# A change to a kernel

A Trainium2 kernel in raw Bass. Each change is traced through the code before it is run; then its result is given, and at the end why.

## The inputs

From the reference program:

~~~python
kernel_name = 'mk_seq_postln_d1_jaxref_r4_8599d7'
~~~

The reference program's inputs, by name, type and shape:

~~~text
L0_attn_x: float32 [8, 1024, 256]
L0_attn_wq: float32 [256, 64]
L0_attn_bq: float32 [64]
L0_attn_wk: float32 [256, 64]
L0_attn_bk: float32 [64]
L0_attn_wv: float32 [256, 64]
L0_attn_bv: float32 [64]
L0_attn_wo: float32 [64, 256]
L0_attn_bo: float32 [256]
L0_ffn_wqkv: float32 [2, 256, 1536]
L0_ffn_q_scale: float32 [2, 64]
L0_ffn_k_scale: float32 [2, 64]
L0_ffn_wo: float32 [2, 512, 256]
L0_ffn_ln_g: float32 [2, 256]
L0_ffn_ln_b: float32 [2, 256]
L0_ffn_w1: float32 [2, 256, 1364]
L0_ffn_b1: float32 [2, 1364]
L0_ffn_w2: float32 [2, 682, 256]
L0_ffn_b2: float32 [2, 256]
~~~

## The kernel

This version passes the check below. Parts that the changes do not touch are left out, as marked.

~~~python
from contextlib import ExitStack
import concourse.bass as bass
from concourse import mybir
ALU = mybir.AluOpType
ACT = mybir.ActivationFunctionType
AX = mybir.AxisListType
F32 = mybir.dt.float32
F32R = mybir.dt.float32r
P = 128
B = 8
S = 1024
NW = S // P
E = 256
KE = E // P
D = 64
H = 8
INNER = H * D
DEPTH = 2
HID = E * 4 * 2 // 3
HF = HID // P
HR = HID - HF * P
W1C = 2 * HF + 1
GR = 64
EPS = 1e-5
NORM_FLOOR = 1e-24
BIG = 3e38
MASK1 = 1e11
MASK2 = 1e24
O_QKV, O_WO = 0, KE * 3 * INNER
O_W1 = O_WO + (INNER // P) * E
O_W2 = O_W1 + KE * W1C * P
NWC = O_W2 + (HF + 1) * E
WCH = DEPTH * NWC // B
TABW = NW * 4 * D
ROWS = S + 1
PB1 = W1C
NPAR = E + 2 * KE + PB1
def post_norm_block(nc, x, wqk, wv, wo0, bqk, bvo, w_all, b2, par, tab_base, tab_scale, masks, cmask, eye, zrow, out):
    x_d = nc.dram_tensor("x_rows", [(DEPTH * B) * ROWS, E], F32).ap()
    mid_d = nc.dram_tensor("mid_rows", [B * ROWS, P], F32).ap()
    wh_d = nc.dram_tensor("w_high", [P, DEPTH * NWC], F32).ap()
    wl_d = nc.dram_tensor("w_low", [P, DEPTH * NWC], F32).ap()
    tab_d = nc.dram_tensor("rope_tables", [P, DEPTH * TABW], F32).ap()
# ... lines 44 to 46 left out
def need(engine, semaphore, value):
    if not isinstance(value, int) or value > 0:
        engine.wait_ge(semaphore, value)
def three_pass(pe, out, lhs, rhs, start, stop):
    (lh, ll), (rh, rl) = lhs, rhs
    pe.matmul(out, lh, rh, start=start, stop=False)
    pe.matmul(out, lh, rl, start=False, stop=False)
    return pe.matmul(out, ll, rh, start=False, stop=stop)
def attention_phase(nc, x, wqk, wv, wo0, bqk, bvo, w_all, tab_base, tab_scale, cmask, eye, zrow,
                    x_d, mid_d, wh_d, wl_d, tab_d):
    with ExitStack() as ctx:
        def sb(name, shape, dt=F32):
            return ctx.enter_context(nc.sbuf_tensor(name, shape, dt))
        def ps(name, shape):
            return ctx.enter_context(nc.psum_tensor(name, shape, F32))
        def sem(name):
            return ctx.enter_context(nc.semaphore(name))
# ... lines 64 to 97 left out
        py = ps("a_py", [P, 512])
        x_in = [sem("a_x_in0"), sem("a_x_in1")]
        consts_in, raw_in = sem("a_consts_in"), sem("a_raw_in")
        x1_out = [sem("a_x1_out0"), sem("a_x1_out1")]
# ... lines 102 to 116 left out
        CONSTS = 16 * (8 + DEPTH)
        def evacs(j):
            return (j + 1 + 3) // 4
        before = [sum(evacs(m) for m in range(j)) for j in range(NW + 1)]
        PER = before[NW]
        @block.sync
        def _(sp):
            sp.dma_start(ident[:], eye).then_inc(consts_in, 16)
            sp.dma_start(wqk_s[:], wqk).then_inc(consts_in, 16)
            sp.dma_start(x_nat[:, 0], x[0:S, :].rearrange("(t p) e -> p t e", p=P)).then_inc(x_in[0], 16)
            sp.dma_start(wv_s[:], wv).then_inc(consts_in, 16)
            sp.dma_start(wo_s[:], wo0).then_inc(consts_in, 16)
            sp.dma_start(bqk_s[:], bqk).then_inc(consts_in, 16)
            sp.dma_start(bvo_s[:], bvo.partition_broadcast(P)).then_inc(consts_in, 16)
            sp.dma_start(cm[:], cmask).then_inc(consts_in, 16)
            sp.dma_start(tab[:], tab_base).then_inc(consts_in, 16)
            for layer in range(DEPTH):
                sp.dma_start(tsc[:, layer], tab_scale[layer].partition_broadcast(P)).then_inc(consts_in, 16)
            sp.dma_start(x_d.rearrange("(b r) e -> b r e", r=ROWS)[:, 0, :], zrow).then_inc(zero_out, 16)
            sp.dma_start(mid_d.rearrange("(b r) e -> b r e", r=ROWS)[:, 0, :], zrow[0:B, 0:P]).then_inc(zero_out, 16)
            def batch(i, parity, more):
                b, nxt = 2 * i + parity, 1 - parity
                if more:
                    need(sp, p_xT, b * (NW // 2))
                    need(sp, s_xbo, b)
                    sp.dma_start(x_nat[:, nxt], x[bass.ds((b + 1) * S, S), :].rearrange("(t p) e -> p t e", p=P))\
                        .then_inc(x_in[nxt], 16)
                need(sp, s_rawl, b)
                sp.dma_start(raw[:], w_all[:, bass.ds(b * WCH, WCH)]).then_inc(raw_in, 16)
                for j in range(NW):
                    if j == 4:
                        sp.wait_ge(s_rawh, b + 1)
                        sp.dma_start(wh_d[:, bass.ds(b * WCH, WCH)], raw_h[:].bitcast(F32)).then_inc(w_out, 16)
                        sp.wait_ge(s_rawl, b + 1)
                        sp.dma_start(wl_d[:, bass.ds(b * WCH, WCH)], raw_l[:].bitcast(F32)).then_inc(w_out, 16)
                    sp.wait_ge(x1_done, NW * b + j + 1)
                    sp.dma_start(x_d[bass.ds(b * ROWS + 1 + j * P, P), :], x1[:, j % 2]).then_inc(x1_out[j % 2], 16)
            with sp.Fori(0, B // 2 - 1) as i:
                batch(i, 0, True)
                batch(i, 1, True)
            batch(B // 2 - 1, 0, True)
            batch(B // 2 - 1, 1, False)
            sp.wait_ge(s_tab, 1)
            sp.dma_start(tab_d, tabs[:]).then_inc(tab_out, 16)
            for j in range(2):
                sp.wait_ge(x1_out[j], 16 * B * NW // 2)
            sp.wait_ge(w_out, 32 * B)
            sp.wait_ge(tab_out, 16)
            sp.wait_ge(zero_out, 32)
        @block.gpsimd
        def _(pool):
            pool.memset(half[:], -0.5).then_inc(s_half, 1)
            pool.wait_ge(s_half, 1)
            pool.wait_ge(consts_in, CONSTS)
            for layer in range(DEPTH):
                ins = pool.tensor_tensor(tabs[:, layer], tab[:],
                                         tsc[:, layer].unsqueeze(1).to_broadcast([P, NW, 4 * D]), ALU.mult)
            ins.then_inc(s_tab, 1)
            with pool.Fori(0, B // 2) as i:
                for par_ in range(2):
                    b = 2 * i + par_
                    pool.wait_ge(x_in[par_], 16 * i + 16)
                    pool.wait_ge(y_done, NW * b)
                    pool.tensor_tensor(x_bo[:], x_nat[:, par_],
                                       bvo_s[:, D:D + E].unsqueeze(1).to_broadcast([P, NW, E]), ALU.add)\
                        .then_inc(s_xbo, 1)
                    for j in range(NW):
                        pool.wait_ge(s_ve, NW * b + j + 1)
                        pool.tensor_tensor(rstd[:, j:j + 1], mv[:, j, 1:2], half[:], ALU.pow).then_inc(s_rstd, 1)
                        if j == 1:
                            pool.wait_ge(s_rawh, b + 1)
                            pool.wait_ge(w_out, 32 * b)
                            pool.tensor_tensor(raw_l[:], raw[:], raw_h[:].bitcast(F32), ALU.subtract)\
                                .then_inc(s_rawl, 1)
        @block.scalar
        def _(act):
            act.wait_ge(consts_in, CONSTS)
            act.activation(wqk_h[:], wqk_s[:], ACT.Copy).then_inc(s_ws, 1)
            act.activation(wv_h[:], wv_s[:], ACT.Copy).then_inc(s_ws, 1)
            with act.Fori(0, B // 2) as i:
                for par_ in range(2):
                    b = 2 * i + par_
                    for n in range(NW // 2):
                        act.wait_ge(p_xT, b * (NW // 2) + n + 1)
                        if n == 0:
                            act.wait_ge(p_v, b)
                        act.activation(xT_h[:, :, n * 256:(n + 1) * 256],
                                       turn[n % 2][:].rearrange("p (k t) -> p k t", k=KE), ACT.Copy).then_inc(h_xT, 1)
                    for n in range(2):
                        act.wait_ge(q_done, 2 * b + n + 1)
                        act.activation(kT[:, n * 512:(n + 1) * 512], score[0][D:2 * D, n * 512:(n + 1) * 512],
                                       ACT.Identity, bias=bqk_s[D:2 * D, 0:1]).then_inc(k_done, 1)
                    for j in range(NW):
                        nk = j + 1
                        act.wait_ge(s_low, NW * b + j + 1)
                        act.activation(prob[:, j % 2, 0:nk * P], prob[:, j % 2, 0:nk * P], ACT.Exp,
                                       bias=low[:, j:j + 1], scale=-1.0, accum_out=rsum[:, j:j + 1]).then_inc(s_exp, 1)
                        for n in range(evacs(j)):
                            c0, c1 = 4 * n, min(4 * n + 4, nk)
                            act.wait_ge(p_pT, PER * b + before[j] + n + 1)
                            act.activation(pT[:, j % 2, c0:c1, :],
                                           turn[(before[j] + n) % 2][:, 0:(c1 - c0) * P].rearrange("p (c t) -> p c t", t=P),
                                           ACT.Copy).then_inc(pT_done, 1)
                        if j == 0:
                            act.wait_ge(raw_in, 16 * b + 16)
                            act.wait_ge(w_out, 32 * b)
                            act.activation(raw_h[:], raw[:], ACT.Copy).then_inc(s_rawh, 1)
# ... lines 224 to 291 left out
        def _(pe):
            pe.wait_ge(consts_in, CONSTS)
            with pe.Fori(0, B // 2) as i:
                for par_ in range(2):
                    b = 2 * i + par_
                    pe.wait_ge(x_in[par_], 16 * i + 16)
                    for n in range(NW // 2):
                        if n == 0:
# ... lines 300 to 324 left out
                    pe.wait_ge(k_done, 2 * b + 2)
                    def scores(j):
                        nk = j + 1
                        if j >= 2:
                            pe.wait_ge(s_low, NW * b + j - 1)
                        for c in range(0, nk * P, 512):
                            w = min(512, nk * P - c)
                            ins = pe.matmul(score[j % 2][:, c:c + w], qT[:, j * P:(j + 1) * P], kT[:, c:c + w],
                                            start=True, stop=True)
                        ins.then_inc(p_s, 1)
                    def turn_probs(j):
                        nk = j + 1
                        pe.wait_ge(s_exp, NW * b + j + 1)
                        for n in range(evacs(j)):
                            m = before[j] + n
                            if m >= 2:
                                pe.wait_ge(pT_done, PER * b + m - 1)
                            for c in range(4 * n, min(4 * n + 4, nk)):
                                ins = pe.transpose(turn[m % 2][:, (c - 4 * n) * P:(c - 4 * n + 1) * P],
                                                   prob[:, j % 2, c * P:(c + 1) * P], ident[:])
                            ins.then_inc(p_pT, 1)
                    def values(j):
                        pe.wait_ge(pT_done, PER * b + before[j + 1])
                        if j == 0:
                            pe.wait_ge(v_done, b + 1)
                        else:
                            pe.wait_ge(z_done, NW * b + j)
                        for c in range(j + 1):
                            ins = pe.matmul(pz[:, 0:D], pT[:, j % 2, c, :], v[:, c, :], start=c == 0, stop=c == j)
                        ins.then_inc(p_z, 1)
# ... lines 355 to 358 left out
                    def project(j):
                        pe.wait_ge(zT_done, NW * b + j + 1)
                        pe.matmul(py[:, 0:E], zT[:, j % 2], wo_s[:], start=True, stop=True).then_inc(p_y, 1)
                    scores(0)
                    for j in range(NW):
                        if j + 1 < NW:
                            scores(j + 1)
                        if j >= 1:
                            turn_z(j - 1)
                        turn_probs(j)
                        if j >= 1:
                            project(j - 1)
                        values(j)
                    turn_z(NW - 1)
                    project(NW - 1)
class Tile:
# ... lines 375 to 379 left out
    def done(self, per, more=0):
        return per * NW * self.i + per * self.off + more
    def slot(self, ring):
        return self.off % ring
    def uses(self, ring, more=0):
        return NW // ring * self.i + self.off // ring + more
    def is_number(self, n):
        return isinstance(self.i, int) and NW * self.i + self.off == n
TILES = DEPTH * B * NW
LAYER = B * NW
LAG_MAX = 5
class Step:
    def __init__(self, i, w, layer=None):
        self.i, self.w, self.layer = i, w, layer
        self.even = w % 2 == 0
    def tile(self, lag):
        off = self.w - lag
        if isinstance(self.i, int):
            g = NW * self.i + off
            return Tile(self.i, off, g // LAYER) if 0 <= g < TILES else None
        return Tile(self.i, off, self.layer)
def all_steps(engine, step, peel_last=False):
    last = DEPTH * B - (1 if peel_last else 0)
    for w in range(NW):
        step(Step(0, w))
    with engine.Fori(1, B) as i:
        for w in range(NW):
            step(Step(i, w, 0))
    for w in range(NW):
        step(Step(B, w))
    with engine.Fori(B + 1, last) as i:
        for w in range(NW):
            step(Step(i, w, 1))
    if peel_last:
        for w in range(NW):
            step(Step(last, w))
    for w in range(LAG_MAX):
        step(Step(DEPTH * B, w))
def layers_phase(nc, b2, par, masks, eye, x_d, mid_d, wh_d, wl_d, tab_d, out):
    with ExitStack() as ctx:
        def sb(name, shape, dt=F32):
            return ctx.enter_context(nc.sbuf_tensor(name, shape, dt))
        def ps(name, shape):
            return ctx.enter_context(nc.psum_tensor(name, shape, F32))
        def sem(name):
            return ctx.enter_context(nc.semaphore(name))
# ... lines 426 to 473 left out
        tab_in = sem("tab_in")
        x_in = [sem(f"x_in{n}") for n in range(4)]
        x1_in = [sem(f"x1_in{n}") for n in range(2)]
        mid_out = [sem(f"mid_out{n}") for n in range(2)]
        shifted_in = [sem(f"shifted_in{n}") for n in range(2)]
        x_out = [sem(f"x_out{n}") for n in range(2)]
        out_out = [sem(f"out_out{n}") for n in range(2)]
        pe_qT, pe_kT, pe_xT, pe_oT, pe_hT = (sem(f"pe_{n}_turned") for n in ("q", "k", "x", "o", "h"))
        pe_q, pe_k, pe_v = (sem(f"pe_{n}_product") for n in ("q", "k", "v"))
        pe_s, pe_pT, pe_pv = sem("pe_scores"), sem("pe_p_turned"), sem("pe_values")
        pe_wo, pe_w1, pe_w2 = sem("pe_wo"), sem("pe_w1"), sem("pe_w2")
        act_qT, act_kT, act_xT, act_oT, act_hT = (sem(f"act_{n}T_h") for n in ("q", "k", "x", "o", "h"))
        act_sq = [sem("act_q_squares"), sem("act_k_squares")]
        act_v, act_exp, act_pT = sem("act_v"), sem("act_exp"), sem("act_pT")
        act_gelu, act_gT = sem("act_gelu"), sem("act_gT_h")
        dve_qT, dve_kT, dve_xT, dve_oT, dve_hT = (sem(f"dve_{n}T_l") for n in ("q", "k", "x", "o", "h"))
        dve_least, dve_qr, dve_kr = sem("dve_least"), sem("dve_q_rope"), sem("dve_k_rope")
        dve_ss = [sem("dve_q_norms_sq"), sem("dve_k_norms_sq")]
        dve_rinv, dve_o, dve_mid = sem("dve_rinv"), sem("dve_o"), sem("dve_mid")
        dve_mv, dve_hn, dve_hv = sem("dve_mean_var"), sem("dve_h_norm"), sem("dve_hT")
        dve_gt, dve_gT = sem("dve_gated"), sem("dve_gT_l")
        dve_x, dve_fmv, dve_out = sem("dve_x_new"), sem("dve_f_mean_var"), sem("dve_out")
# ... lines 496 to 502 left out
        CONSTS = 16 * (3 + DEPTH)
# ... lines 504 to 511 left out
        def key_columns(t):
            own = t.slot(2)
            return slice(own * P, own * P + P) if t.first else slice(0, 2 * P)
        def pair_done(t, per, more=0):
            return per * (NW // 2) * t.i + per * (t.off // 2) + more
        @block.sync
        def _(sp):
# ... lines 519 to 526 left out
            def load_x(t):
                row = t.batch * ROWS + 1 + t.window * P
                n = t.slot(4)
                sp.dma_start(x_sb[:, n, 0:E], x_d[bass.ds(row, P), :]).then_inc(x_in[n], 16)
                sp.dma_start(x_sb[:, n, E:E + P], x_d[bass.ds(row - 1, P), P:E]).then_inc(x_in[n], 16)
            sp.dma_start(ident[:], eye).then_inc(consts_in, 16)
            load_x(Tile(0, 0, 0))
# ... lines 534 to 543 left out
            def step(st_):
                if st_.i is not None and isinstance(st_.i, int) and st_.i == B:
                    if st_.w == 0:
                        sp.wait_ge(pe_v, LAYER)
                        load_weights("qkv", 1)
                        sp.wait_ge(dve_qr, LAYER)
                        load_tables(1)
                    if st_.w == 2:
                        sp.wait_ge(pe_wo, LAYER)
                        load_weights("wo", 1)
                    if st_.w == 4:
                        sp.wait_ge(pe_w1, (HF + 1) * LAYER // 2)
                        load_weights("w1", 1)
                    if st_.w == 5:
                        sp.wait_ge(pe_w2, LAYER)
                        load_weights("w2", 1)
                t = st_.tile(1)
                if t and t.layer == 1:
                    need(sp, pool_res, t.done(1, -1))
                    row = (t.batch - B) * ROWS + 1 + t.window * P
                    sp.dma_start(x1[:, t.slot(2)], x_d[bass.ds(row, P), :]).then_inc(x1_in[t.slot(2)], 16)
                t = st_.tile(3)
                if t:
                    need(sp, mid_out[t.slot(2)], 16 * t.uses(2, 1))
                    prev = Tile(t.i, t.off - 1, t.layer)
                    need(sp, mid_out[prev.slot(2)], 16 * prev.uses(2, 1))
                    row = mid_row(t) - 1
                    sp.dma_start(shifted[:, t.slot(2)], mid_d[bass.ds(row, P), :]).then_inc(shifted_in[t.slot(2)], 16)
                t = st_.tile(5)
                if t and t.layer == 0:
                    sp.wait_ge(dve_x, t.done(1, 1))
                    row = (t.batch + B) * ROWS + 1 + t.window * P
                    sp.dma_start(x_d[bass.ds(row, P), :], xf[:, t.slot(2)]).then_inc(x_out[t.slot(2)], 16)
                t = st_.tile(2)
                if t:
                    sp.wait_ge(dve_mid, t.done(1, 1))
                    sp.dma_start(mid_d[bass.ds(mid_row(t), P), :], mid[:, t.slot(2), P:E])\
                        .then_inc(mid_out[t.slot(2)], 16)
                t = st_.tile(-2)
                if t:
                    need(sp, dve_mid, t.done(1, -3))
                    if t.layer == 1:
                        for back in (0, 1):
                            src = Tile(t.i - B, t.off - back, 0)
                            need(sp, x_out[src.slot(2)], 16 * src.uses(2, 1))
                    load_x(t)
                t = st_.tile(5)
                if t and t.layer == 1:
                    sp.wait_ge(dve_out, t.done(1, 1 - LAYER))
                    row = (t.batch - B) * S + t.window * P
                    sp.dma_start(out[bass.ds(row, P), :], fo[:, t.slot(2)]).then_inc(out_out[t.slot(2)], 16)
            def mid_row(t):
                return (t.batch - t.layer * B) * ROWS + 1 + t.window * P
            all_steps(sp, step, peel_last=True)
            for n in range(2):
                sp.wait_ge(out_out[n], 16 * LAYER // 2)
# ... lines 600 to 602 left out
        def _(pool):
            pool.memset(half[:], -0.5)
            pool.memset(eps[:], EPS).then_inc(pool_half, 1)
            pool.wait_ge(pool_half, 1)
            pool.wait_ge(consts_in, CONSTS)
            def step(st_):
                t = st_.tile(5)
                if t and t.layer == 1:
                    n = t.slot(2)
                    pool.wait_ge(dve_fmv, t.done(1, 1 - LAYER))
                    pool.tensor_tensor(fve[:, n:n + 1], fmv[:, n, 1:2], eps[:, 0:1], ALU.add).then_inc(pool_fve, 1)
                    pool.wait_ge(pool_fve, t.done(1, 1 - LAYER))
                    pool.tensor_tensor(frstd[:, n:n + 1], fve[:, n:n + 1], half[:, 0:1], ALU.pow).then_inc(pool_frstd, 1)
                t = st_.tile(3)
                if t:
                    n = t.slot(2)
                    pool.wait_ge(dve_mv, t.done(1, 1))
                    pool.tensor_tensor(ve[:, n:n + 1], mv[:, n, 1:2], eps[:, 0:1], ALU.add).then_inc(pool_ve, 1)
                    pool.wait_ge(pool_ve, t.done(1, 1))
                    pool.tensor_tensor(rstd[:, n:n + 1], ve[:, n:n + 1], half[:, 0:1], ALU.pow).then_inc(pool_rstd, 1)
                t = st_.tile(2)
                if t:
                    pool.wait_ge(dve_mid, t.done(1, 1))
                    need(pool, dve_x, t.done(1, -3))
                    n = t.slot(4)
                    if t.layer == 0:
                        pool.tensor_tensor(res[:, n], mid[:, t.slot(2)], b2_s[:, 0], ALU.add).then_inc(pool_res, 1)
                    else:
                        pool.tensor_tensor(res[:, n], mid[:, t.slot(2)], b2_s[:, 1], ALU.add).then_inc(pool_r1, 1)
                        pool.wait_ge(x1_in[t.slot(2)], 16 * t.uses(2, 1 - LAYER // 2))
                        pool.wait_ge(pool_r1, t.done(1, 1 - LAYER))
                        pool.tensor_tensor(res[:, n], res[:, n], x1[:, t.slot(2)], ALU.add).then_inc(pool_res, 1)
                t = st_.tile(0)
                if t:
                    slot = t.slot(2)
                    def inverse_norms(n):
                        heads = slice(n * H, (n + 1) * H)
                        pool.tensor_scalar(rt[:, heads], ss[:, heads], NORM_FLOOR, None, ALU.max).then_inc(pool_rt[n], 1)
                        pool.wait_ge(pool_rt[n], t.done(1, 1))
                        pool.tensor_tensor(r[:, slot, heads], rt[:, heads], half[:, heads], ALU.pow)\
                            .then_inc(pool_r[n], 1)
                    pool.wait_ge(dve_ss[1], t.done(1, 1))
                    pool.tensor_tensor(rope_a[:, 1], rope_a[:, 1], rope_b[:, 1], ALU.add).then_inc(pool_ka, 1)
                    inverse_norms(1)
                    pool.wait_ge(pool_r[1], t.done(1, 1))
                    pool.wait_ge(pool_ka, t.done(1, 1))
                    need(pool, pe_kT, t.done(1))
                    pool.tensor_tensor(kn[:].rearrange("p (h d) -> p h d", h=H), rope_a[:, 1],
                                       r[:, slot, H:2 * H].unsqueeze(2).to_broadcast([P, H, D]), ALU.mult)\
                        .then_inc(pool_k, 1)
                    pool.wait_ge(dve_ss[0], t.done(1, 1))
                    need(pool, pe_qT, t.done(1))
                    pool.tensor_tensor(qn[:].rearrange("p (h d) -> p h d", h=H), rope_a[:, 0], rope_b[:, 0], ALU.add)\
                        .then_inc(pool_q, 1)
                    inverse_norms(0)
            all_steps(pool, step)
        @block.scalar
        def _(act):
            act.wait_ge(consts_in, CONSTS)
            def step(st_):
                t = st_.tile(0)
                if t:
                    act.wait_ge(pe_xT, t.done(1, 1))
                    act.activation(xT_h[:], p_mix[:, 0:E].rearrange("p (k t) -> p k t", k=KE), ACT.Copy).then_inc(act_xT, 1)
                a = st_.tile(1)
                if a:
                    act.wait_ge(pe_qT, a.done(1, 1))
                    act.activation(qT_h[:], p_turn[0][:].rearrange("p (c t) -> p c t", t=P), ACT.Copy).then_inc(act_qT, 1)
                    act.wait_ge(pe_kT, a.done(1, 1))
                    act.activation(kT_h[:, :, a.slot(2), :], p_turn[1][:].rearrange("p (c t) -> p c t", t=P), ACT.Copy)\
                        .then_inc(act_kT, 1)
                c = st_.tile(2)
                if c:
                    act.wait_ge(pe_oT, c.done(1, 1))
                    act.activation(oT_h[:], p_val[:].rearrange("p (k t) -> p k t", t=P), ACT.Copy).then_inc(act_oT, 1)
                def probabilities(group):
                    cols = key_columns(a)
                    for h in range(4 * group, 4 * group + 4):
                        act.wait_ge(dve_least, a.done(H, h + 1))
                        act.activation(prob[:, h, cols], prob[:, h, cols], ACT.Exp, bias=least[:, h:h + 1],
                                       scale=-1.0, accum_out=rsum[:, h:h + 1]).then_inc(act_exp, 1)
                def squares(n, product):
                    act.wait_ge(product, t.done(1, 1))
                    need(act, dve_ss[n], t.done(1))
                    act.activation(sq[:, n * H:(n + 1) * H], p_wide[1 - n][:].rearrange("p (h d) -> p h d", h=H),
                                   ACT.Square).then_inc(act_sq[n], 1)
                def turned_probs(group):
                    own = blocks_of(a)
                    for n in range(2):
                        act.wait_ge(pe_pT, a.done(4, 2 * group + n + 1))
                        src = p_turn[n][:].rearrange("p (h b t) -> p h b t", h=2, b=2)
                        act.activation(pT[:, group, 2 * n:2 * n + 2, own[0] if a.first else slice(0, 2), :],
                                       src[:, :, own[0] if a.first else slice(0, 2), :], ACT.Copy).then_inc(act_pT, 1)
                if a:
                    probabilities(0)
                if t:
                    squares(1, pe_k)
                if a:
                    probabilities(1)
                    turned_probs(0)
                if t:
                    squares(0, pe_q)
                if a:
                    turned_probs(1)
                f = st_.tile(4)
                if st_.even and f:
                    act.wait_ge(dve_hv, pair_done(f, 1, 1))
                    act.activation(hT_h[:], hv[:], ACT.Copy).then_inc(act_hT, 1)
                if t:
                    act.wait_ge(pe_v, t.done(1, 1))
                    act.activation(v[:, t.slot(4)], p_wide[0][:], ACT.Copy).then_inc(act_v, 1)
                if st_.even and f:
                    def gate(n):
                        act.wait_ge(pe_w1, pair_done(f, HF + 1, n + 1))
                        need(act, dve_gt, pair_done(f, HF + 1, n - 1))
                        bank = p_wide[(n + 1) % 2]
                        col = 2 * KE + HF + n
                        if n < HF:
                            act.activation(gel[:, n % 2], bank[:, 2 * P:4 * P], ACT.Gelu,
                                           bias=par_s[:, f.layer, col:col + 1]).then_inc(act_gelu, 1)
                        else:
                            act.activation(gel[0:HR, n % 2], bank[GR:GR + HR, 0:2 * P], ACT.Gelu,
                                           bias=par_s[GR:GR + HR, f.layer, col:col + 1]).then_inc(act_gelu, 1)
                    def high(n):
                        rows = P if n < HF else HR
                        act.wait_ge(dve_gt, pair_done(f, HF + 1, n + 1))
                        act.activation(gT_h[0:rows, n], gt[0:rows, n % 3], ACT.Copy).then_inc(act_gT, 1)
                    gate(0)
                    for n in range(1, HF + 1):
                        gate(n)
                        high(n - 1)
                    high(HF)
            all_steps(act, step)
        @block.vector
        def _(dve):
            dve.wait_ge(consts_in, CONSTS)
            def step(st_):
                a, t, c, g, e = (st_.tile(n) for n in (1, 0, 2, 3, 5))
                if t:
                    dve.wait_ge(act_xT, t.done(1, 1))
                    dve.tensor_tensor(xT_l[:], p_mix[:, 0:E].rearrange("p (k t) -> p k t", k=KE),
                                      xT_h[:].bitcast(F32), ALU.subtract).then_inc(dve_xT, 1)
                if a:
                    dve.wait_ge(act_qT, a.done(1, 1))
                    dve.tensor_tensor(qT_l[:], p_turn[0][:].rearrange("p (c t) -> p c t", t=P),
                                      qT_h[:].bitcast(F32), ALU.subtract).then_inc(dve_qT, 1)
                    dve.wait_ge(act_kT, a.done(1, 1))
                    dve.tensor_tensor(kT_l[:, :, a.slot(2), :], p_turn[1][:].rearrange("p (c t) -> p c t", t=P),
                                      kT_h[:, :, a.slot(2), :].bitcast(F32), ALU.subtract).then_inc(dve_kT, 1)
                if c:
                    dve.wait_ge(act_oT, c.done(1, 1))
                    dve.tensor_tensor(oT_l[:], p_val[:].rearrange("p (k t) -> p k t", t=P),
                                      oT_h[:].bitcast(F32), ALU.subtract).then_inc(dve_oT, 1)
                if e:
                    n = e.slot(2)
                    dve.wait_ge(pe_w2, e.done(1, 1))
                    dve.wait_ge(pool_res, e.done(1, 1))
                    if e.layer == 0:
                        need(dve, x_out[n], 16 * e.uses(2))
                    elif e.is_number(LAYER) or e.is_number(LAYER + 1):
                        dve.wait_ge(x_out[n], 16 * LAYER // 2)
                    dve.tensor_tensor(xf[:, n], p_mix[:, 0:E], res[:, e.slot(4)], ALU.add).then_inc(dve_x, 1)
                    if e.layer == 1:
                        dve.wait_ge(dve_x, e.done(1, 1))
                        dve.bn_stats(fst[:, n], xf[:, n])
                if g:
                    n = g.slot(2)
                    dve.wait_ge(shifted_in[n], 16 * g.uses(2, 1))
                    dve.bn_stats(st[:, n, 0], mid[:, n, 0:P])
                    dve.bn_stats(st[:, n, 1], shifted[:, n])
                final = e and e.layer == 1
                if g or final:
                    dve.drain()
# ... lines 776 to 791 left out
                def rotary(n, raised, last):
                    dve.wait_ge(act_sq[n], t.done(1, 1))
                    need(dve, last, t.done(1))
                    if n == 1 and (t.is_number(0) or t.is_number(LAYER)):
                        dve.wait_ge(tab_in, 16 * (t.layer + 1))
                    bank = p_wide[1 - n]
                    src = bank[:].rearrange("p (h s d) -> p h s d", h=H, s=2)
                    table = tab[:, t.window].rearrange("p c (s d) -> p c s d", s=2)
                    dve.tensor_tensor(rope_a[:, n], bank[:].rearrange("p (h d) -> p h d", h=H),
                                      tab[:, t.window, 2 * n].unsqueeze(1).to_broadcast([P, H, D]), ALU.mult)
                    dst = rope_b[:, n].rearrange("p h (s d) -> p h s d", s=2)
                    for s in range(2):
                        ins = dve.tensor_tensor(dst[:, :, s], src[:, :, 1 - s],
                                                table[:, 2 * n + 1, s].unsqueeze(1).to_broadcast([P, H, D // 2]),
                                                ALU.mult)
                    ins.then_inc(raised, 1)
                    need(dve, pool_r[n], t.done(1))
                    dve.tensor_reduce(ss[:, n * H:(n + 1) * H], sq[:, n * H:(n + 1) * H], AX.X, ALU.add)\
                        .then_inc(dve_ss[n], 1)
                def values(group):
                    if group == 0:
                        dve.wait_ge(act_exp, a.done(H, H))
                        dve.reciprocal(rinv[:], rsum[:]).then_inc(dve_rinv, 1)
                        dve.wait_ge(dve_rinv, a.done(1, 1))
                        need(dve, pe_oT, a.done(1))
                    dve.wait_ge(pe_pv, a.done(2, group + 1))
                    dve.tensor_tensor(o[:, group * 256:(group + 1) * 256].rearrange("p (h d) -> p h d", h=4),
                                      p_val[:, 0:256].rearrange("p (h d) -> p h d", h=4),
                                      rinv[:, 4 * group:4 * group + 4].unsqueeze(2).to_broadcast([P, 4, D]),
                                      ALU.mult).then_inc(dve_o, 1)
                if a:
                    least_of(0)
                if g:
                    n = g.slot(2)
                    dve.wait_ge(pool_rstd, g.done(1, 1))
                    need(dve, pe_hT, g.uses(2))
                    dve.tensor_scalar(hn[:, n, 0:P], mid[:, n, 0:P], mv[:, n, 0:1], rstd[:, n:n + 1],
                                      ALU.subtract, ALU.mult)
                    dve.tensor_scalar(hn[:, n, P:E], shifted[:, n], mv[:, n, 0:1], rstd[:, n:n + 1],
                                      ALU.subtract, ALU.mult).then_inc(dve_hn, 1)
                if e and e.layer == 1:
                    n = e.slot(2)
                    dve.wait_ge(pool_frstd, e.done(1, 1 - LAYER))
                    need(dve, out_out[n], 16 * e.uses(2, -LAYER // 2))
                    dve.tensor_scalar(fo[:, n], xf[:, n], fmv[:, n, 0:1], frstd[:, n:n + 1],
                                      ALU.subtract, ALU.mult).then_inc(dve_out, 1)
                if a:
                    least_of(1)
                if c:
                    n = c.slot(2)
                    dve.wait_ge(pe_wo, c.done(1, 1))
                    need(dve, mid_out[n], 16 * c.uses(2))
                    need(dve, pool_res, c.done(1, -1))
                    dve.tensor_tensor(mid[:, n], p_mix[:, 0:E], x_sb[:, c.slot(4), 0:E], ALU.add).then_inc(dve_mid, 1)
                if t:
                    rotary(1, dve_kr, pool_k)
                    rotary(0, dve_qr, pool_q)
                if a:
                    values(0)
                f = st_.tile(4)
                if st_.even and f:
                    dve.wait_ge(pe_hT, pair_done(f, 1, 1))
                    for k in range(KE):
                        ins = dve.tensor_scalar(hv[:, k], p_mix[:, k * 2 * P:(k + 1) * 2 * P],
                                                par_s[:, f.layer, k:k + 1], par_s[:, f.layer, KE + k:KE + k + 1],
                                                ALU.mult, ALU.add)
                    ins.then_inc(dve_hv, 1)
                    dve.wait_ge(act_hT, pair_done(f, 1, 1))
                    dve.tensor_tensor(hT_l[:], hv[:], hT_h[:].bitcast(F32), ALU.subtract).then_inc(dve_hT, 1)
                if a:
                    values(1)
                if st_.even and f:
                    def gated(n):
                        rows = P if n < HF else HR
                        col = 2 * KE + (n if n < HF else 2 * HF)
                        dve.wait_ge(act_gelu, pair_done(f, HF + 1, n + 1))
                        need(dve, act_gT, pair_done(f, HF + 1, n - 2))
                        need(dve, dve_gT, pair_done(f, HF + 1, n - 2))
                        dve.scalar_tensor_tensor(gt[0:rows, n % 3], p_wide[(n + 1) % 2][0:rows, 0:2 * P],
                                                 par_s[0:rows, f.layer, col:col + 1], gel[0:rows, n % 2],
                                                 ALU.add, ALU.mult).then_inc(dve_gt, 1)
                    def low(n):
                        rows = P if n < HF else HR
                        dve.wait_ge(act_gT, pair_done(f, HF + 1, n + 1))
                        dve.tensor_tensor(gT_l[0:rows, n], gt[0:rows, n % 3], gT_h[0:rows, n].bitcast(F32),
                                          ALU.subtract).then_inc(dve_gT, 1)
                    gated(0)
                    for n in range(1, HF + 1):
                        gated(n)
                        low(n - 1)
                    low(HF)
            all_steps(dve, step)
        @block.tensor
        def _(pe):
            pe.wait_ge(consts_in, CONSTS)
            def step(st_):
                a, t, c, e = (st_.tile(n) for n in (1, 0, 2, 5))
                f = st_.tile(4) if st_.even else None
                last_mid, last_pair = st_.tile(3), st_.tile(5)
                def mixed_bank_free():
                    if last_mid:
                        pe.wait_ge(dve_mid, last_mid.done(1, 1))
                    elif st_.tile(6):
                        pe.wait_ge(dve_x, st_.tile(6).done(1, 1))
                    if not st_.even and last_pair:
                        pe.wait_ge(dve_hv, pair_done(last_pair, 1, 1))
                def arrived(name, tile):
                    if tile.is_number(0) or tile.is_number(LAYER):
                        pe.wait_ge(w_in[name], 32 * (tile.layer + 1))
                def turn_qk():
                    need(pe, act_pT, a.done(4))
                    for n, (src, ready, raised) in enumerate(((qn, pool_q, pe_qT), (kn, pool_k, pe_kT))):
                        pe.wait_ge(ready, a.done(1, 1))
                        for m in range(H // 2):
                            ins = pe.transpose(p_turn[n][:, m * P:(m + 1) * P], src[:, m * P:(m + 1) * P], ident[:])
                        ins.then_inc(raised, 1)
                def scores(group):
                    if group == 0:
                        pe.wait_ge(dve_qT, a.done(1, 1))
                        pe.wait_ge(dve_kT, a.done(1, 1))
                        need(pe, dve_least, a.done(H))
                    else:
                        pe.wait_ge(dve_least, a.done(H, 4))
                    cols = key_columns(a)
                    for h in range(4 * group, 4 * group + 4):
                        rows, m, c0 = slice(h % 2 * D, (h % 2 + 1) * D), h // 2, h % 4 // 2 * 2 * P
                        kh, kl = (x_[rows, m].rearrange("p b t -> p (b t)")[:, cols] for x_ in (kT_h, kT_l))
                        ins = three_pass(pe, p_score[h % 2][:, c0 + cols.start:c0 + cols.stop],
                                         (qT_h[rows, m], qT_l[rows, m]), (kh, kl), True, True)
                    ins.then_inc(pe_s, 1)
                def turn_probs(group):
                    for n in range(2):
                        pe.wait_ge(act_exp, a.done(H, 4 * group + 2 * n + 2))
                        if group == 1:
                            pe.wait_ge(act_pT, a.done(4, n + 1))
                        for hh in range(2):
                            h = 4 * group + 2 * n + hh
                            for b in blocks_of(a):
                                ins = pe.transpose(p_turn[n][:, (2 * hh + b) * P:(2 * hh + b + 1) * P],
                                                   prob[:, h, b * P:(b + 1) * P], ident[:])
                        ins.then_inc(pe_pT, 1)
                def values(group):
                    if group == 0:
                        pe.wait_ge(act_v, a.done(1, 1))
                        if c:
                            pe.wait_ge(dve_oT, c.done(1, 1))
                    else:
                        pe.wait_ge(dve_o, a.done(2, 1))
                    pe.wait_ge(act_pT, a.done(4, 2 * group + 2))
                    blocks = blocks_of(a)
                    for hh in range(4):
                        h = 4 * group + hh
                        for b in blocks:
                            slot = a.slot(4) if b == a.slot(2) else (a.off - 1) % 4
                            ins = pe.matmul(p_val[:, hh * D:(hh + 1) * D], pT[:, group, hh, b],
                                            v[:, slot, h * D:(h + 1) * D], start=b == blocks[0], stop=b == blocks[-1])
                    ins.then_inc(pe_pv, 1)
                def project(n, bank, raised):
                    for k in range(KE):
                        cols = slice(n * INNER, (n + 1) * INNER)
                        ins = three_pass(pe, bank[:], (xT_h[:, k], xT_l[:, k]), (wqkv[0][:, k, cols], wqkv[1][:, k, cols]),
                                         k == 0, k == KE - 1)
                    ins.then_inc(raised, 1)
                if t:
                    mixed_bank_free()
                    n = t.slot(4)
                    pe.wait_ge(x_in[n], 32 * t.uses(4, 1))
                    for k in range(KE):
                        ins = pe.transpose(p_mix[:, k * P:(k + 1) * P], x_sb[:, n, k * E:k * E + P], ident[:])
                    ins.then_inc(pe_xT, 1)
                if a:
                    turn_qk()
                if c:
                    pe.wait_ge(dve_o, c.done(2, 2))
                    for m in range(INNER // P):
                        ins = pe.transpose(p_val[:, m * P:(m + 1) * P], o[:, m * P:(m + 1) * P], ident[:])
                    ins.then_inc(pe_oT, 1)
                if e:
                    if t:
                        pe.wait_ge(dve_xT, t.done(1, 1))
                    else:
                        mixed_bank_free()
                    arrived("w2", e)
                    pair = Tile(e.i, e.off - e.slot(2), e.layer)
                    pe.wait_ge(dve_gT, pair_done(pair, HF + 1, HF + 1))
                    c0 = e.slot(2) * P
                    for n in range(HF + 1):
                        rows = P if n < HF else HR
                        ins = three_pass(pe, p_mix[:, 0:E], (gT_h[0:rows, n, c0:c0 + P], gT_l[0:rows, n, c0:c0 + P]),
                                         (w2[0][0:rows, n], w2[1][0:rows, n]), n == 0, n == HF)
                    ins.then_inc(pe_w2, 1)
                if a:
                    scores(0)
                if t:
                    if not e:
                        pe.wait_ge(dve_xT, t.done(1, 1))
                    need(pe, act_v, t.done(1))
                    if not st_.even and last_pair:
                        pe.wait_ge(dve_gt, pair_done(last_pair, HF + 1, HF + 1))
                    arrived("qkv", t)
                    project(1, p_wide[0], pe_k)
                if a:
                    scores(1)
                if c:
                    if e:
                        pe.wait_ge(dve_x, e.done(1, 1))
                    pe.wait_ge(dve_oT, c.done(1, 1))
                    arrived("wo", c)
                    for m in range(INNER // P):
                        ins = three_pass(pe, p_mix[:, 0:E], (oT_h[:, m], oT_l[:, m]), (wo[0][:, m], wo[1][:, m]),
                                         m == 0, m == INNER // P - 1)
                    ins.then_inc(pe_wo, 1)
                if a:
                    turn_probs(0)
                if t:
                    need(pe, dve_qr, t.done(1))
                    project(0, p_wide[1], pe_q)
                if a:
                    values(0)
                    turn_probs(1)
                if f:
                    if c:
                        pe.wait_ge(dve_mid, c.done(1, 1))
                    elif e:
                        pe.wait_ge(dve_x, e.done(1, 1))
                    pe.wait_ge(dve_hn, f.done(1, 2))
                    for k in range(KE):
                        for m in range(2):
                            ins = pe.transpose(p_mix[:, (2 * k + m) * P:(2 * k + m + 1) * P],
                                               hn[:, m, k * P:(k + 1) * P], ident[:])
                    ins.then_inc(pe_hT, 1)
                if t:
                    pe.wait_ge(dve_kr, t.done(1, 1))
                    project(2, p_wide[0], pe_v)
                if a:
                    values(1)
                if f:
                    pe.wait_ge(dve_hT, pair_done(f, 1, 1))
                    arrived("w1", f)
                    for n in range(HF + 1):
                        if n == 0 and t:
                            pe.wait_ge(dve_qr, t.done(1, 1))
                        elif n == 1 and t:
                            pe.wait_ge(act_v, t.done(1, 1))
                        elif n >= 2:
                            pe.wait_ge(dve_gt, pair_done(f, HF + 1, n - 1))
                        bank = p_wide[(n + 1) % 2]
                        parts = [(n, 0, P), (HF + n, 2 * P, P)] if n < HF else [(2 * HF, 0, GR + HR)]
                        for chunk, at, width in parts:
                            for k in range(KE):
                                cols = slice(chunk * P, chunk * P + width)
                                ins = three_pass(pe, bank[0:width, at:at + 2 * P],
                                                 (w1[0][:, k, cols], w1[1][:, k, cols]), (hT_h[:, k], hT_l[:, k]),
                                                 k == 0, k == KE - 1)
                        ins.then_inc(pe_w1, 1)
            all_steps(pe, step)
def kernel(**inputs):
    import numpy as np
    import concourse.bacc as bacc
    from concourse.bass_utils import run_bass_kernel_spmd
    a = {n.removeprefix("L0_"): np.asarray(v) for n, v in inputs.items()}
    def chunks(w, width=None):
        rows = -(-w.shape[0] // P) * P
        full = np.zeros((rows, w.shape[1]), w.dtype)
        full[:w.shape[0]] = w
        return full.reshape(rows // P, P, w.shape[1]).transpose(1, 0, 2)
    def by_chunk(w):
        tail = np.zeros(w.shape[:-1] + (P,), w.dtype)
        tail[..., 0:HR] = w[..., HF * P:HID]
        tail[..., GR:GR + HR] = w[..., HID + HF * P:]
        return np.concatenate([w[..., 0:HF * P], w[..., HID:HID + HF * P], tail], axis=-1)
    w_all = np.concatenate([
        np.concatenate([chunks(w).reshape(P, -1) for w in (
            a["ffn_wqkv"][n], a["ffn_wo"][n], by_chunk(a["ffn_w1"][n]), a["ffn_w2"][n])], axis=1)
        for n in range(DEPTH)], axis=1)
    par = np.stack([np.concatenate([
        a["ffn_ln_g"][n].reshape(KE, P).T, a["ffn_ln_b"][n].reshape(KE, P).T,
        by_chunk(a["ffn_b1"][n]).reshape(W1C, P).T], axis=1) for n in range(DEPTH)], axis=1)
    swap = lambda s: np.concatenate([s[..., D // 2:], s[..., :D // 2]], axis=-1)
    qs, ks = a["ffn_q_scale"], a["ffn_k_scale"]
    tab_scale = np.concatenate([qs, swap(qs), ks, swap(ks)], axis=-1)
# ... lines 1073 to 1076 left out
    angle = np.tile((pos[:, None] * inv_freq[None, :]).astype(f), (1, 2)).astype(np.float64)
    base = ((half_idx + f(0.4 * D)) / f(1.4 * D)).astype(f).astype(np.float64)
    power = ((pos - S // 2) / f(P // 2)).astype(np.float64)
    decay = np.tile(base[None, :] ** power[:, None], (1, 2))
# ... lines 1081 to 1108 left out
    t = {n[3:]: nc.dram_tensor(n, v.shape, F32, kind="ExternalInput").ap() for n, v in arrays.items()}
    out = nc.dram_tensor("out_rows", (B * S, E), F32, kind="ExternalOutput").ap()
# ... lines 1111 to 1114 left out
~~~

## The check

Each version is built for the chip and then run in the instruction-level simulator with its race detector on. The run must end, and the outputs must be finite and agree with the reference within bounds. A version can fail by a data race, a semaphore race, a deadlock, NaN or inf, wrong values, a read of memory that it has not written, or a refusal by the build. The simulator fills memory that was never written with NaN and refuses most reads of bytes that still belong to an earlier tile.

## Change 1, to the kernel above

~~~diff
--- before.py
+++ after.py
@@ -660,10 +660,12 @@
         def _(act):
             act.wait_ge(consts_in, CONSTS)
             def step(st_):
-                t = st_.tile(0)
-                if t:
-                    act.wait_ge(pe_xT, t.done(1, 1))
+                t, u = st_.tile(0), st_.tile(-1)
+                def turned_x(u):
+                    act.wait_ge(pe_xT, u.done(1, 1))
                     act.activation(xT_h[:], p_mix[:, 0:E].rearrange("p (k t) -> p k t", k=KE), ACT.Copy).then_inc(act_xT, 1)
+                if t and t.is_number(0):
+                    turned_x(t)
                 a = st_.tile(1)
                 if a:
                     act.wait_ge(pe_qT, a.done(1, 1))
@@ -711,6 +713,8 @@
                 if t:
                     act.wait_ge(pe_v, t.done(1, 1))
                     act.activation(v[:, t.slot(4)], p_wide[0][:], ACT.Copy).then_inc(act_v, 1)
+                if u and not (st_.even and f):
+                    turned_x(u)
                 if st_.even and f:
                     def gate(n):
                         act.wait_ge(pe_w1, pair_done(f, HF + 1, n + 1))
@@ -731,17 +735,22 @@
                     for n in range(1, HF + 1):
                         gate(n)
                         high(n - 1)
+                        if u and n == 1:
+                            turned_x(u)
                     high(HF)
-            all_steps(act, step)
+            all_steps(act, step, peel_last=True)
         @block.vector
         def _(dve):
             dve.wait_ge(consts_in, CONSTS)
             def step(st_):
                 a, t, c, g, e = (st_.tile(n) for n in (1, 0, 2, 3, 5))
-                if t:
-                    dve.wait_ge(act_xT, t.done(1, 1))
+                u, f = st_.tile(-1), st_.tile(4)
+                def turned_x(u):
+                    dve.wait_ge(act_xT, u.done(1, 1))
                     dve.tensor_tensor(xT_l[:], p_mix[:, 0:E].rearrange("p (k t) -> p k t", k=KE),
                                       xT_h[:].bitcast(F32), ALU.subtract).then_inc(dve_xT, 1)
+                if t and t.is_number(0):
+                    turned_x(t)
                 if a:
                     dve.wait_ge(act_qT, a.done(1, 1))
                     dve.tensor_tensor(qT_l[:], p_turn[0][:].rearrange("p (c t) -> p c t", t=P),
@@ -848,7 +857,6 @@
                     rotary(0, dve_qr, pool_q)
                 if a:
                     values(0)
-                f = st_.tile(4)
                 if st_.even and f:
                     dve.wait_ge(pe_hT, pair_done(f, 1, 1))
                     for k in range(KE):
@@ -858,6 +866,8 @@
                     ins.then_inc(dve_hv, 1)
                     dve.wait_ge(act_hT, pair_done(f, 1, 1))
                     dve.tensor_tensor(hT_l[:], hv[:], hT_h[:].bitcast(F32), ALU.subtract).then_inc(dve_hT, 1)
+                elif u:
+                    turned_x(u)
                 if a:
                     values(1)
                 if st_.even and f:
@@ -879,14 +889,17 @@
                     for n in range(1, HF + 1):
                         gated(n)
                         low(n - 1)
+                        if u and n == 1:
+                            turned_x(u)
                     low(HF)
-            all_steps(dve, step)
+            all_steps(dve, step, peel_last=True)
         @block.tensor
         def _(pe):
             pe.wait_ge(consts_in, CONSTS)
             def step(st_):
                 a, t, c, e = (st_.tile(n) for n in (1, 0, 2, 5))
                 f = st_.tile(4) if st_.even else None
+                u = st_.tile(-1)
                 last_mid, last_pair = st_.tile(3), st_.tile(5)
                 def mixed_bank_free():
                     if last_mid:
@@ -952,13 +965,14 @@
                         ins = three_pass(pe, bank[:], (xT_h[:, k], xT_l[:, k]), (wqkv[0][:, k, cols], wqkv[1][:, k, cols]),
                                          k == 0, k == KE - 1)
                     ins.then_inc(raised, 1)
-                if t:
-                    mixed_bank_free()
-                    n = t.slot(4)
-                    pe.wait_ge(x_in[n], 32 * t.uses(4, 1))
+                def turn_x(u):
+                    n = u.slot(4)
+                    pe.wait_ge(x_in[n], 32 * u.uses(4, 1))
                     for k in range(KE):
                         ins = pe.transpose(p_mix[:, k * P:(k + 1) * P], x_sb[:, n, k * E:k * E + P], ident[:])
                     ins.then_inc(pe_xT, 1)
+                if t and t.is_number(0):
+                    turn_x(t)
                 if a:
                     turn_qk()
                 if c:
@@ -990,8 +1004,6 @@
                         pe.wait_ge(dve_gt, pair_done(last_pair, HF + 1, HF + 1))
                     arrived("qkv", t)
                     project(1, p_wide[0], pe_k)
-                if a:
-                    scores(1)
                 if c:
                     if e:
                         pe.wait_ge(dve_x, e.done(1, 1))
@@ -1002,13 +1014,11 @@
                                          m == 0, m == INNER // P - 1)
                     ins.then_inc(pe_wo, 1)
                 if a:
+                    scores(1)
                     turn_probs(0)
                 if t:
                     need(pe, dve_qr, t.done(1))
                     project(0, p_wide[1], pe_q)
-                if a:
-                    values(0)
-                    turn_probs(1)
                 if f:
                     if c:
                         pe.wait_ge(dve_mid, c.done(1, 1))
@@ -1020,9 +1030,18 @@
                             ins = pe.transpose(p_mix[:, (2 * k + m) * P:(2 * k + m + 1) * P],
                                                hn[:, m, k * P:(k + 1) * P], ident[:])
                     ins.then_inc(pe_hT, 1)
+                if a:
+                    values(0)
+                    turn_probs(1)
                 if t:
                     pe.wait_ge(dve_kr, t.done(1, 1))
                     project(2, p_wide[0], pe_v)
+                if u and not f:
+                    if c:
+                        pe.wait_ge(dve_mid, c.done(1, 1))
+                    elif t:
+                        pe.wait_ge(dve_xT, t.done(1, 1))
+                    turn_x(u)
                 if a:
                     values(1)
                 if f:
@@ -1044,7 +1063,10 @@
                                                  (w1[0][:, k, cols], w1[1][:, k, cols]), (hT_h[:, k], hT_l[:, k]),
                                                  k == 0, k == KE - 1)
                         ins.then_inc(pe_w1, 1)
-            all_steps(pe, step)
+                        if u and n == 1:
+                            pe.wait_ge(dve_hv, pair_done(f, 1, 1))
+                            turn_x(u)
+            all_steps(pe, step, peel_last=True)
 def kernel(**inputs):
     import numpy as np
     import concourse.bacc as bacc
~~~

### Trace

1. The diff, in order.
 - ACT: `xT_h` is produced for `u = st_.tile(-1)`, one tile ahead. It follows the `v` copy in steps without a pair, and `high(0)` in pair steps. Tile 0 keeps the old place. The loop gets `peel_last=True`.
 - DVE: the same for `xT_l`, after `values(0)` or after `low(0)`. `f` is bound earlier.
 - PE: `turn_x(u)` writes `p_mix` after the `v` projection, or after w1 chunk 1 in pair steps. The `mixed_bank_free()` call ahead of x is removed.
 - PE: `scores(1)` goes behind wo. `values(0)` and `turn_probs(1)` go behind the `hT` transposes.
 - PE and DVE loops are also peeled. Semaphores involved: `pe_xT`, `act_xT`, `dve_xT`, `x_in`, and `dve_mid` and `dve_hv` ahead of the turn.

2. Tile numbers. NW=8, B=8, LAYER=64, TILES=128.
 - Step 0 does tile 0 through `t.is_number(0)`, then tile 1 as `u`.
 - Step(0,7) does tile 8. In the loop, `i`=7, w=7 gives off 8, so `done(1,1)` = 56+8+1 = 65, which is tile 64.
 - Step(8,0) does tile 65, and its own t=64 is not repeated because `is_number(0)` is false.
 - Step(15,6) does tile 127. In Step(15,7), g=128 yields None.
 Each tile is turned exactly once on the three engines. Without the peel, a symbolic last trip would have asked for tile 128; `Fori(9, 15)` plus Step(15,w) prevents that. `turn_x` uses only `slot`, `uses` and `done`, so a stale symbolic layer is harmless.

3. Do the three engines agree on where u goes? PE sets `f` to None on odd steps and tests `not f`. ACT tests `not (st_.even and f)`, with `f` assigned above that line. DVE uses `elif u` under `if st_.even and f`. These are the same condition. In pair steps all three use n == 1, and HF = 682//128 = 5, so that trip exists.

4. Is `p_mix` free when x is turned?
 - Step 0: the last user is tile 0's x, and `elif t:` waits for `dve_xT` 1.
 - Step 1: c is absent; the wait is for `dve_xT` 2, tile 1's read.
 - Odd middle step 9: the last writer is wo for tile 7. `pe.wait_ge(dve_mid, c.done(1, 1))` waits for 8, set by the DVE add that reads `p_mix`.
 - Even step 8: the last writer is the `hT` transposes for the pair 4,5, which fill all 512 columns. `dve_hv` at 3 comes from the second of the two in-order DVE reads.
 ACT reads `p_mix` only in this tile's copy, and DVE reads the turned x only after `act_xT`. No bank meeting there.

5. Is x's result read before the bank is overwritten? The next step's first `p_mix` write is w2 when e exists, behind `dve_xT, t.done(1, 1)`. Without e, the same wait stands before `project(1, ...)`, ahead of wo. For step 9, t=9 and the wait is 10, raised in step 8. In the tail t is None: step 128 calls `mixed_bank_free()`, where `last_mid` is tile 125 and waits for 126, the last `p_mix` reader in step 127. Step 129 adds `dve_hv` for the pair done in step 128. The removed call thus has a replacement at each use.

6. Can the early copy overwrite `xT_h` or `xT_l` while tile t is still projected? ACT waits for `pe_xT` of u. PE issues `turn_x(u)` after the q, k and v projections, and the Trainium skill's TensorE page states that MATMULs start and complete in program order, so all reads of t's halves are over. DVE's read of the old `xT_h` finished by `dve_xT`, which PE awaited before projecting. DVE then writes `xT_l` after `act_xT` of u. Both halves are safe.

7. Is the x tile loaded in time? `sp` loads tile s+2 in step s, gated by `dve_mid` of tile s−2. PE turns tile s+2 in step s+1, after that add. The count for tile 8 is `32 * uses(4,1)` = 96, three loads of two transfers in slot 0. Tile 1 has to come from the prelude, since step 0 loads tile 2; those lines are left out and not guessed at. Refill of a slot waits for `dve_mid` of its old tile, which follows PE's earlier read through `pe_wo`.
 At the layer change, `sp` in step 64 waits for `pe_v` 64 and `dve_qr` 64, both raised in step 63. Tile 65, needed in PE step 64, was requested in `sp` step 63. Step 66 waits for `pe_wo` 64 from step 65, step 68 for `pe_w1` 192 from step 66, and step 69 for `pe_w2` 64 from step 68. No circle is formed.

8. Does moving `scores(1)` behind wo block DVE? DVE's order is `xf`, stats, `least_of(0)`, `hn`, `least_of(1)`, `mid`. Wo needs `dve_x` and `dve_oT`, both ahead of the least work. Then `scores(1)` needs the first four `dve_least`, and `least_of(1)` follows it (its body is left out). `mid` comes afterwards with `pe_wo` already raised.

9. Do the `hT` transposes ahead of `values(0)` deadlock? They need `dve_mid` of c and `dve_hn` through tile(3). Both precede DVE's rotary and `values(0)`, and require only `scores(1)`, wo and Pool results. ACT can meanwhile run `turned_probs(0)` and `squares(0)`, since q is projected earlier. It stops at `turned_probs(1)` until PE continues. After that, `values(0)` gives DVE its `pe_pv`, DVE raises `dve_o` and `dve_hv`, ACT raises `act_hT`, and PE reaches `values(1)`. `p_val` stays protected by `dve_oT` and `dve_o`, and `p_turn` by `act_exp` and `act_pT`.

10. The pair-step middle.
 - PE raises `pe_w1` for chunks 0 and 1, then turns x.
 - ACT does gate(0), gate(1), high(0), x, gate(2).
 - DVE does gated(0), gated(1), low(0), x, gated(2).
 high(0) needs gated(0), low(0) needs high(0), and gated(1) needs gate(1). None of these needs x. PE's chunk 2 waits for one `dve_gt`, already coming. The chain drains.

11. The non-pair middle: DVE waits for `act_xT` before `values(1)`. ACT gets there after the `v` copy, which needs `pe_v`, which needs `dve_kr` from the rotary already run. PE's turn needs only `dve_mid`, so this also progresses. No increment count changes, so each wait keeps one meaning.

12. Weighing: the riskiest new access is PE's early write to `p_mix` with tile u. It is closed by `dve_mid` or `dve_hv` before it and by `dve_xT` ahead of the next step's w2 or wo. The overwrite of `xT_h` is closed by `pe_xT` behind the v projection. No fault was found in the printed lines; what remains open is the left-out prelude and the `least_of` body. The forecast is a pass.

Verdict before the run: it passes the check (chance of passing: 88 in 100).

### Result

The version passed the check.

## Why change 1 passed

A near version deadlocked:

~~~text
DeadlockException: Deadlock detected!
simulate(): machine quiescent with 16 timeline(s) still parked — deadlock:
  The program has branches, so an instruction said to be still to come may never run.
  Core 0: PE is stuck at I-15331 (Matmult, kernel.py:972): x_in0 (Sem147) is 1024 and must be >= 1056. Everything found on this core that adds to it has run; SP I-
~~~

From that version to this one:

~~~diff
--- before.py
+++ after.py
@@ -739,5 +739,5 @@
                             turned_x(u)
                     high(HF)
-            all_steps(act, step)
+            all_steps(act, step, peel_last=True)
         @block.vector
         def _(dve):
@@ -893,5 +893,5 @@
                             turned_x(u)
                     low(HF)
-            all_steps(dve, step)
+            all_steps(dve, step, peel_last=True)
         @block.tensor
         def _(pe):
@@ -1067,5 +1067,5 @@
                             pe.wait_ge(dve_hv, pair_done(f, 1, 1))
                             turn_x(u)
-            all_steps(pe, step)
+            all_steps(pe, step, peel_last=True)
 def kernel(**inputs):
     import numpy as np
~~~

The near version broke at the end of the tile sequence. `u = st_.tile(-1)` asks for a tile one ahead. The bound `0 <= g < TILES` is tested only when `isinstance(self.i, int)`; with a loop index, `Tile` is returned unchecked.

Without the peel, the second loop runs to `i` = 15. At w = 7, `u` has off 8, which is tile 128, although only tiles 0 to 127 exist. `turn_x` then computes slot 8 % 4 = 0 and `uses(4, 1)` = 2·15 + 2 + 1 = 33, so it waits for 32·33 = 1056. SP already steps with `peel_last=True` and loads 32 tiles into slot 0, giving 32·32 = 1024. The near version's message prints those numbers: `x_in0` is 1024 and must be >= 1056, with PE stuck.

The differing lines, `all_steps(pe, step, peel_last=True)` and its ACT and DVE counterparts, make the last group `Step(15, w)` with a Python number. At w = 7, g = 128 gives `None`, so all three engines skip it. ACT and DVE unpeeled would likewise have asked for `pe_xT` or `act_xT` at 129 (not run separately).

The rule comes from the code: a lookahead step that would go past the last tile needs a concrete last trip here. The unpeeled loops were safe before, as ACT, DVE and PE then used no negative lag.

On a chip. No chip run of this version is shown, and a pass in the simulator leaves that open.

The trace in hindsight. The forecast was right, but two say "only" too broadly: step 9 leaves out DVE's waits on `shifted_in` and `mid_out`, and step 11 leaves out PE's wait on `x_in`, which step 7 covers.

Step 2 decided the case the near version exposes: it said a symbolic last trip "would have asked for tile 128", and 1056 against 1024 is that tile's missing load. Step 12 ranked the early `p_mix` write as the riskiest access; the near run points to the loop end instead, though step 2 had closed it.

Two steps left something open. Step 7 left tile 1's load to the left-out prelude, and step 8 rested on the left-out body of `least_of`. The pass shows both hold in the simulator. The bank argument of steps 4 and 5 rests on printed waits: `dve_mid` or `dve_hv` before the write (`dve_xT` in steps 0 and 1), `dve_xT` after it.

To carry over. When work is moved one tile ahead in a loop whose index is symbolic, compute the last trip's tile number and its semaphore target, and check that the loop form lets the bound drop that tile on every engine that takes part.
